# A change to a kernel

A Trainium2 kernel in raw Bass. Each change is traced through the code before it is run; then its result is given, and at the end why.

## The inputs

From the reference program:

~~~python
kernel_name = 'mk_adaln_d4_jaxref_r8_67c218'
~~~

The reference program's inputs, by name, type and shape:

~~~text
L0_attn_u: float32 [1, 2048, 128]
L0_attn_W_in: float32 [128, 2320]
L0_attn_conv_w: float32 [256, 4]
L0_attn_conv_b: float32 [256]
L0_attn_delta_param: float32 [16]
L0_attn_W_gate: float32 [128, 256]
L0_attn_norm_w: float32 [256]
L0_attn_W_out: float32 [256, 128]
L0_ffn_Wg: float32 [8, 128]
L0_ffn_W1: float32 [8, 512, 128]
L0_ffn_b1: float32 [8, 512]
L0_ffn_W2: float32 [8, 128, 512]
L0_ffn_b2: float32 [8, 128]
L0_c: float32 [1, 128]
L0_wmod: float32 [128, 768]
L1_attn_W_write: float32 [128, 128]
L1_attn_W_read: float32 [128, 128]
L1_attn_decay: float32 []
L1_attn_log_alpha: float32 []
L1_ffn_ln_g: float32 [128]
L1_ffn_ln_b: float32 [128]
L1_ffn_bn_g: float32 [128]
L1_ffn_bn_b: float32 [128]
L1_ffn_bn_mean: float32 [128]
L1_ffn_bn_var: float32 [128]
L1_ffn_Wr: float32 [128, 8]
L1_ffn_br: float32 [8]
L1_ffn_W_down: float32 [8, 128, 64]
L1_ffn_b_down: float32 [8, 64]
L1_ffn_W_up: float32 [8, 64, 128]
L1_ffn_b_up: float32 [8, 128]
L1_c: float32 [1, 128]
L1_wmod: float32 [128, 768]
L2_attn_Wq: float32 [8, 128, 128]
L2_attn_bq: float32 [8, 128]
L2_attn_Wk: float32 [8, 128, 128]
L2_attn_bk: float32 [8, 128]
L2_attn_Wv: float32 [8, 128, 128]
L2_attn_bv: float32 [8, 128]
L2_attn_Wo: float32 [8, 128, 128]
L2_attn_bo: float32 [8, 128]
L2_attn_ln1_s: float32 [8, 128]
L2_attn_ln1_b: float32 [8, 128]
L2_attn_Wf1: float32 [8, 128, 512]
L2_attn_bf1: float32 [8, 512]
L2_attn_Wf2: float32 [8, 512, 128]
L2_attn_bf2: float32 [8, 128]
L2_attn_ln2_s: float32 [8, 128]
L2_attn_ln2_b: float32 [8, 128]
L2_ffn_w_gate: float32 [352, 128]
L2_ffn_w_up: float32 [352, 128]
L2_ffn_w_down: float32 [128, 352]
L2_c: float32 [1, 128]
L2_wmod: float32 [128, 768]
L3_attn_W_in: float32 [128, 256]
L3_attn_W_xproj: float32 [128, 128]
L3_attn_W_dt: float32 [64, 128]
L3_attn_b_dt: float32 [128]
L3_attn_W_out: float32 [128, 128]
L3_attn_b_out: float32 [128]
L3_attn_W_res: float32 [128, 32]
L3_attn_A_log: float32 [16]
L3_ffn_gate_w: float32 [16, 128]
L3_ffn_gate_bias: float32 [16]
L3_ffn_Wg: float32 [16, 64, 128]
L3_ffn_Wu: float32 [16, 64, 128]
L3_ffn_Wd: float32 [16, 128, 64]
L3_ffn_Ws_g: float32 [128, 128]
L3_ffn_Ws_u: float32 [128, 128]
L3_ffn_Ws_d: float32 [128, 128]
L3_c: float32 [1, 128]
L3_wmod: float32 [128, 768]
~~~

## The kernel

This version passes the check below. Parts that the changes do not touch are left out, as marked.

~~~python
from contextlib import ExitStack
import numpy as np
import concourse.bass as bass
from concourse import mybir
P = 128
T = 2048
CH = 512
NCH = T // CH
NT = T // P
ALU = mybir.AluOpType
ACT = mybir.ActivationFunctionType
F32 = mybir.dt.float32
AX_X = mybir.AxisListType.X
AX_XY = mybir.AxisListType.XY
class Stage:
# ... lines 16 to 24 left out
    def sb(self, name, *shape):
        return self.ctx.enter_context(self.nc.sbuf_tensor(f"{self.name}_{name}", list(shape), F32))
    def ps(self, name, *shape):
        return self.ctx.enter_context(self.nc.psum_tensor(f"{self.name}_{name}", list(shape), F32))
    def sem(self, name):
        s = self.ctx.enter_context(self.nc.semaphore(f"{self.name}_{name}"))
        self.sems.append(s)
        return s
# ... lines 33 to 36 left out
class Chain:
    def __init__(self, eng, sem):
        self.eng, self.sem, self.n = eng, sem, 0
    def link(self, ins):
        self.n += 1
        ins.then_inc(self.sem, 1)
        self.eng.wait_ge(self.sem, self.n)
def ch(j):
    return slice(j * CH, (j + 1) * CH)
def over(ap, n, axis=1):
    shape = list(ap.shape)
    return ap.unsqueeze(axis).broadcast_to(shape[:axis] + [n] + shape[axis:])
# ... lines 49 to 77 left out
class Constants:
    def __init__(self, tile):
# ... lines 80 to 86 left out
        self.mean, self.ident, self.upto, self.before, self.bits = (q[n] for n in "mean ident upto before bits".split())
        self.head, self.sel8 = q["head"], q["sel8"]
        self.sel_pair, self.rank, self.eps32, self.h0 = (q[n] for n in "sel_pair rank eps32 h0".split())
# ... lines 90 to 92 left out
def load(nc, pairs, name):
    with Stage(nc, name) as st:
        loaded = st.sem("loaded")
# ... lines 96 to 105 left out
def stage_modulation(nc, c, conds, wmods, mod):
    with Stage(nc, "mod") as st:
# ... lines 108 to 114 left out
        loaded, silu, done, step = st.sem("loaded"), st.sem("silu"), st.sem("done"), st.sem("step")
        with nc.Block() as block:
# ... lines 117 to 123 left out
            def _(act):
                act.wait_ge(loaded, 16 * 8)
                nc.scalar.activation(ex[:], cond[:], ACT.Exp, scale=-1.0).then_inc(silu, 1)
            @block.vector
            def _(dve):
# ... lines 129 to 131 left out
                chain.link(nc.vector.reciprocal(ex[:], ex[:]))
# ... lines 133 to 152 left out
def stage_norm(nc, c, name, x, out, gain, shift, eps):
    with Stage(nc, name) as st:
        sq = st.sb("sq", P, T)
        var, root, r2, ve, rstd = [st.sb(n, P, NT) for n in "var root r2 ve rstd".split()]
# ... lines 157 to 159 left out
        mean_done, centered, squared, var_done, var_read, log_done, root_done, step, rstd_done, spread, scaled = [
            st.sem(n) for n in ("mean_done centered squared var_done var_read log_done root_done step rstd_done "
                                "spread scaled").split()]
        with nc.Block() as block:
# ... lines 164 to 182 left out
            def _(act):
# ... lines 184 to 188 left out
                nc.scalar.activation(root[:], var[:], ACT.Ln).then_inc(log_done, 1)
                act.wait_ge(log_done, 1)
                nc.scalar.activation(root[:], root[:], ACT.Exp, scale=-0.5).then_inc(root_done, 1)
# ... lines 192 to 212 left out
def stage_conv(nc, c, h, w_x, conv_w, conv_b, xc):
    with Stage(nc, "conv") as st:
# ... lines 215 to 217 left out
        zeroed, projected, copied, step, summed = [st.sem(n) for n in "zeroed projected copied step summed".split()]
# ... lines 219 to 256 left out
def stage_ssm(nc, c, x, h, xc, w_b, w_c, w_dt, w_gate, w_out, delta, gate):
    with Stage(nc, "ssm") as st:
# ... lines 259 to 267 left out
        z, za, sp_in, sa, se, la, scol, slast, we, es, el = [
            st.sb(n, P, HEADS) for n in "z za sp_in sa se la scol slast we es el".split()]
# ... lines 270 to 276 left out
        start = st.sem("start")
# ... lines 278 to 284 left out
        hc_ready, x_ready, proj, evac, z_ready, sp_a, sp_e, sp_l, dve_step, gate_exp = [
            st.sem(n) for n in "hc_ready x_ready proj evac z_ready sp_a sp_e sp_l dve_step gate_exp".split()]
        scol_done, srow_done, score_done, diff_done, dec_done, mix_done, scol_read, last_read = [
            st.sem(n) for n in "scol_done srow_done score_done diff_done dec_done mix_done scol_read last_read".split()]
        expd, xw_ready, inter_done, state_done, y_done, act_step, normed, rstd_done = [
            st.sem(n) for n in "expd xw_ready inter_done state_done y_done act_step normed rstd_done".split()]
        gate_copied = st.sem("gate_copied")
        mask_done, carry_done = st.sem("mask_done"), st.sem("carry_done")
        y_scaled, turned, turned_read, out_done = [st.sem(n) for n in "y_scaled turned turned_read out_done".split()]
        with nc.Fori(0, NT) as i:
            tok = bass.ds(i * P, P)
            with ExitStack() as banks, nc.Block() as block:
# ... lines 297 to 322 left out
                def _(act):
                    act.wait_ge(gate_copied, 1)
                    nc.scalar.activation(gt[:], gt[:], ACT.Exp, scale=-1.0).then_inc(gate_exp, 1)
                    act.wait_ge(sp_a, 1)
                    nc.scalar.activation(se[:], sa[:], ACT.Exp, scale=-1.0).then_inc(sp_e, 1)
                    act.wait_ge(sp_e, 1)
                    nc.scalar.activation(se[:], se[:], ACT.Ln, bias=c.col("one")).then_inc(sp_l, 1)
# ... lines 330 to 336 left out
                def _(dve):
# ... lines 338 to 354 left out
                    chain.link(nc.vector.reciprocal(gt[:], gt[:]))
# ... lines 356 to 360 left out
            with ExitStack() as banks, nc.Block() as block:
# ... lines 362 to 415 left out
                def _(act):
                    for q in range(4):
                        act.wait_ge(diff_done, q + 1)
                        nc.scalar.activation(dec[:, 4 * q:4 * q + 4], dec[:, 4 * q:4 * q + 4], ACT.Exp).then_inc(dec_done, 1)
                    act.wait_ge(scol_read, 1)
                    nc.scalar.activation(es[:], scol[:], ACT.Exp).then_inc(expd, 1)
                    act.wait_ge(last_read, 4)
                    nc.scalar.activation(el[:], slast[:], ACT.Exp).then_inc(expd, 1)
                    act.wait_ge(last_read, 5)
                    nc.scalar.activation(we[:], we[:], ACT.Exp).then_inc(expd, 1)
# ... lines 426 to 428 left out
                    nc.scalar.activation(rstd[:], ms[:], ACT.Ln, scale=1.0 / 256, bias=c.col("rms_eps")).then_inc(act_step, 1)
                    act.wait_ge(act_step, 2)
                    nc.scalar.activation(rstd[:], rstd[:], ACT.Exp, scale=-0.5).then_inc(rstd_done, 1)
                @block.vector
                def _(dve):
# ... lines 434 to 444 left out
                    def mix(q):
                        g = dec[:, 4 * q:4 * q + 4]
                        dve.wait_ge(dec_done, q + 1)
                        nc.vector.tensor_tensor(g, g, over(c.upto, 4), ALU.mult).then_inc(mask_done, 1)
# ... lines 449 to 475 left out
                    nc.vector.tensor_tensor(carry[:].rearrange("p (q n) -> p q n", q=8),
                                            p_st[:, 0:256].rearrange("p (q n) -> p q n", q=8), over(c.head, 8),
# ... lines 478 to 528 left out
def stage_route(nc, c, name, h, w_router, n, weights, cwt):
    with Stage(nc, name) as st:
        logits = st.sb("logits", P, NT, n)
        cw = st.sb("cw", P, NT, n)
        done, step, weighed, turned = [st.sem(k) for k in "done step weighed turned".split()]
# ... lines 534 to 559 left out
def weights_top2(nc, st, c, logits, cw):
    code, hot1, hot2, left = [st.sb(k, P, NT, 8) for k in "code hot1 hot2 left".split()]
    m1, m2, place, e2, den = [st.sb(k, P, NT) for k in "m1 m2 place e2 den".split()]
    gap_ready, exp_ready = st.sem("gap_ready"), st.sem("exp_ready")
    wide8 = lambda t: t[:].unsqueeze(2).broadcast_to([P, NT, 8])
    def act_program(act):
        act.wait_ge(gap_ready, 1)
        nc.scalar.activation(e2[:], e2[:], ACT.Exp).then_inc(exp_ready, 1)
    def dve_program(dve, chain):
# ... lines 569 to 574 left out
        chain.link(nc.vector.tensor_scalar(den[:], e2[:], 1.0, None, ALU.add))
        chain.link(nc.vector.reciprocal(den[:], den[:]))
        chain.link(nc.vector.tensor_tensor(hot2[:], hot2[:], wide8(e2), ALU.mult))
        chain.link(nc.vector.tensor_tensor(hot1[:], hot1[:], hot2[:], ALU.add))
        return nc.vector.tensor_tensor(cw[:], hot1[:], wide8(den), ALU.mult)
    return dve_program, act_program
def stage_experts_gelu(nc, c, x, h, cwt, w1, b1, w2, b2, gate):
    E, K = 8, 4
    units = [(e, k) for e in range(E) for k in range(K)]
    with Stage(nc, "eg") as st:
# ... lines 585 to 589 left out
        hidden, weight, activated, scaled, summed = [st.sem(n) for n in "hidden weight activated scaled summed".split()]
        with nc.Fori(0, NCH) as j:
            tok = bass.ds(j * CH, CH)
            with nc.Block() as block:
# ... lines 594 to 615 left out
                def _(act):
                    for u, (e, k) in enumerate(units):
# ... lines 618 to 620 left out
                        nc.scalar.activation(act_out[u % 2][:], p_h[u % 3][:], ACT.Gelu,
                                             bias=b1[:, e, k:k + 1]).then_inc(activated, 1)
# ... lines 623 to 635 left out
def weights_grouped(nc, st, c, logits, cw):
    code, scores, biased, hot, left, taken = [st.sb(k, P, NT, 16) for k in "code scores biased hot left taken".split()]
# ... lines 638 to 644 left out
    m, place, total = [st.sb(k, P, NT) for k in "m place total".split()]
    bias = st.bias
    exp_ready = st.sem("exp_ready")
    asked = st.sem("asked")
    def act_program(act):
        act.wait_ge(asked, 1)
        nc.scalar.activation(scores[:], logits[:], ACT.Exp, scale=-1.0).then_inc(exp_ready, 1)
    def groups(t):
        return t[:].rearrange("p t (g e) -> p (t g) e", g=4)
    def dve_program(dve, chain):
# ... lines 655 to 659 left out
        chain.link(nc.vector.reciprocal(scores[:], scores[:]))
        chain.link(nc.vector.tensor_tensor(biased[:], scores[:], over(bias[:], NT), ALU.add))
# ... lines 662 to 680 left out
        chain.link(nc.vector.reciprocal(total[:], total[:]))
# ... lines 682 to 684 left out
def stage_experts_swiglu(nc, c, x, h, cwt, w_g, w_u, w_d, gate):
    U = 9
    with Stage(nc, "es") as st:
# ... lines 688 to 692 left out
        gates, ups, weight, activated, gated, scaled, summed = [
            st.sem(n) for n in "gates ups weight activated gated scaled summed".split()]
# ... lines 695 to 758 left out
def layer3_experts(nc, c, a, mod, x, h):
    m = mod[:, 3]
    stage_norm(nc, c, "n3b", x, h, m[:, 4:5], m[:, 3:4], 1e-5)
    with Stage(nc, "l3f") as st:
# ... lines 763 to 765 left out
        bias = st.sb("bias", P, 16)
        cwt = st.sb("cwt", 16, T)
        load(nc, [(w_router[:], a["L3_ffn_gate_w"]), (bias[:], a["L3_ffn_gate_bias"].partition_broadcast(P)),
# ... lines 769 to 771 left out
        def weights(nc, stage, c, logits, cw):
            stage.bias = bias
# ... lines 774 to 776 left out
def stage_memory(nc, c, x, hp, w_write, w_read, decay, log_alpha, gate):
    with Stage(nc, "mem") as st:
# ... lines 779 to 786 left out
        rt, wt, wtok, v, vg, rg, sc, reads, tmp = [st.sb(n, P, P) for n in "rt wt wtok v vg rg sc reads tmp".split()]
        p_v, p_wt, p_s, p_r, p_m, p_o = [st.ps(f"p_{n}", P, P) for n in "v wt s r m o".split()]
        gamma_made, step = st.sem("gamma_made"), st.sem("step")
        with nc.Block() as block:
            @block.scalar
            def _(act):
                nc.scalar.activation(alpha[:], log_alpha, ACT.Sigmoid)
                nc.scalar.activation(alpha_inv[:], log_alpha, ACT.Sigmoid, scale=-1.0)
                nc.scalar.activation(powers[:, 0:1], decay, ACT.Sigmoid).then_inc(gamma_made, 1)
            @block.vector
            def _(dve):
# ... lines 798 to 810 left out
                chain.link(nc.vector.reciprocal(alpha_inv[:], alpha_inv[:]))
                nc.vector.tensor_tensor(alpha[:], alpha[:], alpha_inv[:], ALU.mult)
        taken, projected, v_read, turned_read, scored, weighed, r_scaled, read_done, reads_copied, mem_done, out_done, mixed = [
            st.sem(n) for n in ("taken projected v_read turned_read scored weighed r_scaled read_done reads_copied "
                                "mem_done out_done mixed").split()]
        with nc.Fori(0, NT) as i:
            tok = bass.ds(i * P, P)
            with nc.Block() as block:
                @block.tensor
                def _(pe):
# ... lines 821 to 825 left out
                    nc.tensor.matmul(p_r[:], memory[:], rg[:], start=True, stop=False)
# ... lines 827 to 842 left out
                def _(dve):
                    nc.vector.tensor_copy(rt[:], hp[:, bass.ds(i * P + 1, P)]).then_inc(taken, 1)
                    dve.wait_ge(taken, 2)
                    nc.vector.tensor_tensor(rg[:], rt[:], from_start, ALU.mult).then_inc(r_scaled, 1)
# ... lines 847 to 862 left out
def stage_adapter(nc, c, x, z, k, gate):
    with Stage(nc, "ad") as st:
        zs, var, zb = st.sb("zs", P, 1), st.sb("var", P, 1), st.sb("zb", P, 1)
        probs, code, hot = st.sb("probs", P, 8), st.sb("code", P, 8), st.sb("hot", P, 8)
        top, nmax, total, place, amount = [st.sb(n, P, 1) for n in "top nmax total place amount".split()]
# ... lines 868 to 874 left out
        step, asked, root, root2, ready, logits, expd, picked, hidden, relued, up, scaled, added = [st.sem(n) for n in (
            "step asked root root2 ready logits expd picked hidden relued up scaled added").split()]
        with nc.Block() as block:
# ... lines 878 to 892 left out
            def _(act):
                nc.scalar.activation(var[:], k["bn_var"][:], ACT.Ln, bias=c.col("ln_eps")).then_inc(root, 1)
                act.wait_ge(root, 1)
                nc.scalar.activation(var[:], var[:], ACT.Exp, scale=-0.5).then_inc(root2, 1)
                act.wait_ge(asked, 1)
                nc.scalar.activation(probs[:], probs[:], ACT.Exp, bias=nmax[:], accum_out=total[:]).then_inc(expd, 1)
                for j in range(NCH):
# ... lines 900 to 902 left out
                    nc.scalar.activation(hid[j][:], p_h[j % 2][:], ACT.Relu, bias=b_down[:]).then_inc(relued, 1)
            @block.vector
            def _(dve):
# ... lines 906 to 916 left out
                chain.link(nc.vector.reciprocal(total[:], total[:]))
# ... lines 918 to 957 left out
def layer1_adapter(nc, c, a, mod, x, h):
    m = mod[:, 1]
    stage_norm(nc, c, "n1b", x, h, m[:, 4:5], m[:, 3:4], 1e-5)
    with Stage(nc, "l1f") as st:
        z = st.sb("z", P, T)
        k = {n: st.sb(n, P, 1) for n in "ln_g ln_b bn_g bn_b bn_mean bn_var".split()}
# ... lines 964 to 973 left out
def stage_linear_attention(nc, c, cur, w):
    with Stage(nc, "la") as st:
# ... lines 976 to 985 left out
        (step, projected, k_low, k_exp, q_low, q_exp, k_used, q_made, v_used, den_ready, log_done, inverted, refined, v_made,
         attended, activated) = [st.sem(n) for n in ("step projected k_low k_exp q_low q_exp k_used q_made v_used den_ready log_done "
                                           "inverted refined v_made attended activated").split()]
        with nc.Block() as block:
# ... lines 990 to 1001 left out
            def _(act):
                nc.scalar.preload_act_table_set("natural_log_exp_and_others")
                for j in range(NCH):
                    act.wait_ge(k_low, j + 1)
                    nc.scalar.activation(lowk[j % 2][:], lowk[j % 2][:], ACT.Exp).then_inc(k_exp, 1)
                    act.wait_ge(q_low, j + 1)
                    nc.scalar.activation(low[:, ch(j)], low[:, ch(j)], ACT.Exp).then_inc(q_exp, 1)
                for j in range(NCH):
                    act.wait_ge(den_ready, j + 1)
                    nc.scalar.activation(inv[:, ch(j)], low[:, ch(j)], ACT.Ln).then_inc(log_done, 1)
                    act.wait_ge(log_done, j + 1)
                    nc.scalar.activation(inv[:, ch(j)], inv[:, ch(j)], ACT.Exp, scale=-1.0).then_inc(inverted, 1)
                for j in range(NCH):
                    act.wait_ge(attended, j + 1)
                    nc.scalar.activation(low[:, ch(j)], p_o[j][:], ACT.Gelu_apprx_tanh, bias=w["bo"]).then_inc(activated, 1)
            @block.vector
            def _(dve):
# ... lines 1019 to 1048 left out
                for j in range(NCH):
                    nc.vector.tensor_scalar(low[:, ch(j)], q[:, ch(j)], total[:, 0:1], 1e-6, ALU.mult, ALU.add).then_inc(den_ready, 1)
# ... lines 1051 to 1061 left out
def stage_feed_forward(nc, c, cur, w):
    units = [(j, k) for j in range(NCH) for k in range(FF)]
    with Stage(nc, "ff") as st:
# ... lines 1065 to 1068 left out
        hidden, activated, summed, out_done, added = [st.sem(n) for n in "hidden activated summed out_done added".split()]
        with nc.Block() as block:
# ... lines 1071 to 1089 left out
            def _(act):
                def finish(j):
# ... lines 1092 to 1094 left out
                    nc.scalar.activation(out[j % 2][:], p_o[j % 2][:], ACT.Gelu_apprx_tanh, bias=w["bf2"]).then_inc(out_done, 1)
                for u, (j, k) in enumerate(units):
# ... lines 1097 to 1099 left out
                    nc.scalar.activation(hid[u % 3][:], p_h[u % 3][:], ACT.Gelu_apprx_tanh,
                                         bias=w["bf1"][:, k:k + 1]).then_inc(activated, 1)
# ... lines 1102 to 1133 left out
def quantize(nc, chain, src, mag, q, pick, scale, inv, sign, rows, blocks):
# ... lines 1135 to 1138 left out
    chain.link(nc.vector.tensor_reduce(scale, by(mag), AX_X, ALU.max))
    chain.link(nc.vector.tensor_scalar(scale, scale, 1.0 / 6.0, 1e-12, ALU.mult, ALU.max))
    chain.link(nc.vector.reciprocal(inv, scale))
# ... lines 1142 to 1150 left out
    return nc.vector.tensor_tensor(by(q), by(q), wide(scale), ALU.mult)
# ... lines 1152 to 1154 left out
def stage_quantize_weights(nc, c, raw_gu, raw_d, wq_gu, wq_d):
    with Stage(nc, "qw") as st:
        N = 8 * P
        mag, q, pick, sign = [st.sb(n, P, N) for n in "mag q pick sign".split()]
        scale, inv = st.sb("scale", P, 64), st.sb("inv", P, 64)
        p_t = [st.ps(f"p_t{b}", P, CH) for b in range(3)]
        step, signed, quantized, turned = [st.sem(n) for n in "step signed quantized turned".split()]
        with nc.Block() as block:
# ... lines 1163 to 1179 left out
            def _(dve):
                chain = Chain(dve, step)
                dve.wait_ge(signed, 1)
                quantize(nc, chain, raw_gu, mag[0:IP, 0:N], q[0:IP, 0:N], pick[0:IP, 0:N], scale[0:IP, 0:64],
# ... lines 1184 to 1189 left out
                quantize(nc, chain, raw_d, mag[:, 0:INTER], q[:, 0:INTER], pick[:, 0:INTER], scale[:, 0:22],
# ... lines 1191 to 1193 left out
def stage_fp4_mlp(nc, c, x, h, wq_gu, wq_d, gate):
    G = 4
    with Stage(nc, "fp4") as st:
        ht, mag, q, pick, sign = [st.sb(n, P, G * P) for n in "ht mag q pick sign".split()]
        scale, inv = st.sb("scale", P, 32), st.sb("inv", P, 32)
# ... lines 1199 to 1202 left out
        hmag, hq, hpick, hsign = [st.sb(n, P, G * INTER) for n in "hmag hq hpick hsign".split()]
        hscale, hinv = st.sb("hscale", P, G * 22), st.sb("hinv", P, G * 22)
        hqt = st.sb("hqt", IP, G, IK, P)
        step, sliced, turned, copied, signed, quantized, q_turned, q_copied = [st.sem(n) for n in (
            "step sliced turned copied signed quantized q_turned q_copied").split()]
        proj_g, proj_u, silu_done, hid_made, hsigned, hquantized, h_turned, h_copied, out_done = [st.sem(n) for n in (
            "proj_g proj_u silu_done hid_made hsigned hquantized h_turned h_copied out_done").split()]
        with nc.Fori(0, NCH) as j:
            tok = bass.ds(j * CH, CH)
            with ExitStack() as banks, nc.Block() as block:
# ... lines 1213 to 1243 left out
                def _(dve):
                    chain = Chain(dve, step)
                    nc.vector.tensor_copy(hsl[:].rearrange("p g n -> p (g n)"), h[:, tok]).then_inc(sliced, 1)
                    dve.wait_ge(turned, 1)
                    nc.vector.tensor_copy(ht[:], p_t[:].rearrange("p g n -> p (g n)")).then_inc(copied, 1)
                    dve.wait_ge(copied, 1)
                    dve.wait_ge(signed, 1)
                    quantize(nc, chain, ht[:], mag[:], q[:], pick[:], scale[:], inv[:], sign[:], P, 32).then_inc(quantized, 1)
                    dve.wait_ge(q_turned, 1)
                    nc.vector.tensor_copy(qt[:], p_q[:]).then_inc(q_copied, 1)
                    for g in range(G):
                        dve.wait_ge(silu_done, g + 1)
                        dve.wait_ge(proj_u, g + 1)
                        nc.vector.tensor_tensor(hid[:, g], sg[:, g], p_u[g % 2][:, 0:INTER], ALU.mult).then_inc(hid_made, 1)
                    dve.wait_ge(hid_made, G)
                    dve.wait_ge(hsigned, 1)
                    quantize(nc, chain, hid[:].rearrange("p g n -> p (g n)"), hmag[:], hq[:], hpick[:], hscale[:], hinv[:],
                             hsign[:], P, G * 22).then_inc(hquantized, 1)
                    dve.wait_ge(hquantized, 1)
            with ExitStack() as banks, nc.Block() as block:
                p_h = [banks.enter_context(nc.psum_tensor(f"fp4_p_h{g}", [IP, IK, P], F32)) for g in range(G)]
                p_o = banks.enter_context(nc.psum_tensor("fp4_p_o", [P, CH], F32))
                @block.tensor
                def _(pe):
                    for g in range(G):
                        for k in range(IK):
                            at = g * INTER + k * IP
                            last = nc.tensor.transpose(p_h[g][:, k], hq[:, at:at + IP], c.ident)
                        last.then_inc(h_turned, 1)
                    pe.wait_ge(h_copied, G)
                    for k in range(IK):
                        last = nc.tensor.matmul(p_o[:].rearrange("p (g n) -> p g n", g=G), wq_d[:, k], hqt[:, :, k],
                                                start=(k == 0), stop=(k == IK - 1))
                    last.then_inc(out_done, 1)
                @block.vector
                def _(dve):
                    for g in range(G):
                        dve.wait_ge(h_turned, g + 1)
                        nc.vector.tensor_copy(hqt[:, g], p_h[g][:]).then_inc(h_copied, 1)
                    dve.wait_ge(out_done, 1)
                    nc.vector.scalar_tensor_tensor(out=x[:, tok], in0=p_o[:], scalar=gate, in1=x[:, tok],
                                                   op0=ALU.mult, op1=ALU.add)
            st.zero_semaphores()
def layer2_fp4(nc, c, a, mod, x, h):
    m = mod[:, 2]
    stage_norm(nc, c, "n2b", x, h, m[:, 4:5], m[:, 3:4], 1e-5)
    with Stage(nc, "l2f") as st:
        raw_gu, raw_d = st.sb("raw_gu", IP, 8, P), st.sb("raw_d", P, INTER)
        wq_gu, wq_d = st.sb("wq_gu", P, 2 * INTER), st.sb("wq_d", IP, IK, P)
        load(nc, [(raw_gu[:, 0:4], a["L2_ffn_w_gate"].rearrange("(k p) n -> p k n", p=IP)),
                  (raw_gu[:, 4:8], a["L2_ffn_w_up"].rearrange("(k p) n -> p k n", p=IP)),
                  (raw_d[:], a["L2_ffn_w_down"])], "l2f_load")
        stage_quantize_weights(nc, c, raw_gu[:].rearrange("p k n -> p (k n)"), raw_d[:], wq_gu[:], wq_d[:])
        stage_fp4_mlp(nc, c, x, h, wq_gu, wq_d, m[:, 5:6])
SN = 16
SC = 32
NCHUNK = T // SC
AT_EXP = 13
MADE_AHEAD = 10
FILLERS = 3
def stage_scan(nc, c, dt_sb, dtx, y_out, tab, a_neg):
    with Stage(nc, "scan") as st:
        rows = [st.sb(f"rows{b}", P, SC, 4, 32) for b in range(2)]
        drive = [st.sb(f"drive{b}", P, SC, 2, 32) for b in range(2)]
        expo = st.sb("expo", P, SC, SN)
# ... lines 1309 to 1315 stand in the diff
        power = st.sb("power", P, 2, SN, 2)
        pairs = st.sb("pairs", P, 2, 64)
        carr = [st.ps(f"carr{b}", P, 512) for b in range(2)]
        to_act, to_act2, in_act, to_dve, to_dve2, to_dve3 = [
# ... lines 1320 to 1329 stand in the diff
         lm2_ready, lmag_ready, lv_ready, rv_ready, csq_ready, lc_ready, w_in, mag_ready, lg_ready, lgd_ready,
         smag_ready, ug_in, e2s_ready, v_ready, vsq_ready, v2_ready, vm_ready, dots_ready, al_ready, xam_ready,
         c2_ready, cdot_ready, w_ready, units_ready, un_ready, cross_ready, p_ready, s_ready, gu_ready, ug_ready,
         den_ready, rec_ready, zeroed) = [st.sem(n) for n in (
             "rows_in dt_a alpha am_made drive_made y_prod y_sum begun h_ready carrier t2_ready lm1_ready "
             "lm2_ready lmag_ready lv_ready rv_ready csq_ready lc_ready w_in mag_ready lg_ready lgd_ready "
             "smag_ready ug_in e2s_ready v_ready vsq_ready v2_ready vm_ready dots_ready al_ready xam_ready "
             "c2_ready cdot_ready w_ready units_ready un_ready cross_ready p_ready s_ready gu_ready ug_ready "
             "den_ready rec_ready zeroed").split()]
        def load_rows(sp, t0, b):
            sp.dma_start(rows[b][:], tab[t0:t0 + SC, :, :].partition_broadcast(P)).then_inc(rows_in, 16)
        quarter = lambda k: slice(k * (SC // 4), (k + 1) * (SC // 4))
        half = lambda k: slice(k * (SC // 2), (k + 1) * (SC // 2))
        def dt_times_a(t0, k):
            n = SC // 2
            return nc.vector.tensor_tensor(
                expo[:, half(k)], dt_sb[:, t0 + k * n:t0 + (k + 1) * n].unsqueeze(2).broadcast_to([P, n, SN]),
                over(a_neg[:], n), ALU.mult)
        def make_drive(t0, b, r):
            return nc.vector.scalar_tensor_tensor(
                out=drive[b][:, r].rearrange("p k n -> p (k n)"), in0=rows[b][:, r, 1:3].rearrange("p k n -> p (k n)"),
                scalar=dtx[:, t0 + r:t0 + r + 1], in1=eps64[:].rearrange("p k n -> p (k n)"), op0=ALU.mult, op1=ALU.add)
        def make_am(b, n, k):
            scale, bias = ((-0.25, 1.25), (-1.0, 1.0))[n]
            return nc.scalar.activation(am[b][:, half(k), n], expo[:, half(k)], ACT.Copy, scale=scale, bias=bias)
        def times_c(b, k):
            return nc.vector.tensor_tensor(prod[:, quarter(k)], rows[b][:, quarter(k), 3, :],
                                           hist[b][:, quarter(k)].rearrange("p t c n -> p t (c n)"), ALU.mult)
        def sum_y(t0, k):
            q = SC // 4
            return nc.vector.tensor_reduce(y_out[:, t0 + k * q:t0 + (k + 1) * q], prod[:, quarter(k)], AX_X, ALU.add)
        with nc.Block() as block:
            @block.sync
            def _(sp):
                load_rows(sp, 0, 0)
            @block.scalar
            def _(act):
                nc.scalar.preload_act_table_set("natural_log_exp_and_others")
                act.wait_ge(dt_a, 2)
                nc.scalar.activation(expo[:], expo[:], ACT.Exp).then_inc(alpha, 1)
                act.wait_ge(alpha, 1)
                for n in range(2):
                    for k in range(2):
                        make_am(0, n, k).then_inc(am_made, 1)
            @block.vector
            def _(dve):
                for k in range(2):
                    dt_times_a(0, k).then_inc(dt_a, 1)
                nc.vector.memset(zrc, 0.0).then_inc(begun, 1)
                nc.vector.memset(pairs[:], 0.0).then_inc(begun, 1)
                nc.vector.memset(eps64[:], 0.0).then_inc(begun, 1)
                dve.wait_ge(begun, 3)
                nc.vector.tensor_copy(eps64[:, 0], c.eps32).then_inc(begun, 1)
                nc.vector.tensor_copy(eps64[:, 1, SN:2 * SN], c.eps32[:, 0:SN]).then_inc(begun, 1)
                nc.vector.memset(rows[1][:], 0.0).then_inc(begun, 1)
                nc.vector.memset(rec[:], 1.01).then_inc(begun, 1)
                nc.vector.memset(hist[1][:], 0.0).then_inc(zeroed, 1)
                dve.wait_ge(zeroed, 1)
                nc.vector.tensor_copy(hist[1][:, SC - 1].rearrange("p c n -> p (c n)"), c.h0).then_inc(begun, 1)
                dve.wait_ge(begun, 8)
                dve.wait_ge(rows_in, 16)
                for r in range(SC):
                    make_drive(0, 0, r).then_inc(drive_made, 1)
        st.zero_semaphores()
        with nc.Block() as block:
            @block.sync
            def _(sp):
                for m in range(NCHUNK - 1):
                    sp.wait_ge(y_prod, 4 * m + 4)
                    load_rows(sp, (m + 1) * SC, (m + 1) % 2)
                sp.wait_ge(rows_in, 16 * (NCHUNK - 1))
            @block.tensor
            def _(pe):
                for s in range(T):
                    b, r = (s - 1) // SC % 2, (s - 1) % SC
                    nc.tensor.matmul(carr[s % 2][:, 0:32], c.mean, c.eps32, start=True, stop=False)
                    if s:
                        pe.wait_ge(h_ready, s)
                    nc.tensor.matmul(carr[s % 2][:, 0:32], c.mean, hist[b][:, r].rearrange("p c n -> p (c n)"),
                                     start=False, stop=True).then_inc(carrier, 1)
            @block.scalar
            def _(act):
                for s in range(T):
                    m, r = divmod(s, SC)
                    if s:
                        act.wait_ge(rec_ready, s)
                    nc.scalar.activation(t2[:], rec[:], ACT.Square, bias=-1.0).then_inc(t2_ready, 1)
                    act.wait_ge(t2_ready, s + 1)
                    nc.scalar.activation(lm1, t2[:], ACT.Ln, bias=1e-8).then_inc(lm1_ready, 1)
                    act.wait_ge(lm1_ready, s + 1)
                    nc.scalar.activation(lm2, lm1, ACT.Exp, scale=0.5).then_inc(lm2_ready, 1)
                    act.wait_ge(lm2_ready, s + 1)
                    nc.scalar.activation(lmag, lm2, ACT.Ln, bias=1e-8).then_inc(lmag_ready, 1)
                    act.wait_ge(carrier, s + 1)
                    nc.scalar.activation(flat(csq), carr[s % 2][:, 0:32], ACT.Square).then_inc(csq_ready, 1)
                    act.wait_ge(v2_ready, s + 1)
                    nc.scalar.activation(lv, v2, ACT.Ln).then_inc(lv_ready, 1)
                    act.wait_ge(c2_ready, s + 1)
                    nc.scalar.activation(lc, c2, ACT.Ln).then_inc(lc_ready, 1)
                    act.wait_ge(lv_ready, s + 1)
                    nc.scalar.activation(rv, lv, ACT.Exp, scale=-0.5).then_inc(rv_ready, 1)
                    act.wait_ge(lc_ready, s + 1)
                    nc.scalar.activation(odd(zrc), lc, ACT.Exp, scale=-0.5).then_inc(w_in, 1)
                    act.wait_ge(w_ready, s + 1)
                    nc.scalar.activation(mag, odd(w), ACT.Exp).then_inc(mag_ready, 1)
                    if r in (AT_EXP, AT_EXP + 1) and m + 1 < NCHUNK:
                        k = r - AT_EXP
                        act.wait_ge(dt_a, 2 * m + k + 1)
                        nc.scalar.activation(expo[:, half(k)], expo[:, half(k)], ACT.Exp).then_inc(alpha, 1)
                    if AT_EXP + 2 <= r < AT_EXP + 6 and m + 1 < NCHUNK:
                        n, k = divmod(r - AT_EXP - 2, 2)
                        act.wait_ge(alpha, 2 * m + k + 1)
                        make_am((m + 1) % 2, n, k).then_inc(am_made, 1)
                    act.wait_ge(s_ready, 2 * s + 1)
                    nc.scalar.activation(lg, odd(s_floor), ACT.Ln, bias=1e-8).then_inc(lg_ready, 1)
                    act.wait_ge(s_ready, 2 * s + 2)
                    nc.scalar.activation(lgd, odd(s_dir), ACT.Ln, bias=1e-36).then_inc(lgd_ready, 1)
                    act.wait_ge(lg_ready, s + 1)
                    nc.scalar.activation(smag, lg, ACT.Exp, scale=0.5).then_inc(smag_ready, 1)
                    act.wait_ge(lgd_ready, s + 1)
# ... lines 1450 to 1455 stand in the diff
                flat4 = lambda t: t[:].rearrange("p k c n -> p (k c) n")
                for s in range(T):
                    m, r = divmod(s, SC)
                    b = m % 2
                    h_in = hist[(s - 1) // SC % 2][:, (s - 1) % SC]
                    if s and r == 0:
                        dve.wait_ge(drive_made, SC * m)
                        dve.wait_ge(am_made, 4 * m)
                    if s:
                        dve.wait_ge(h_ready, s)
                    nc.vector.tensor_tensor(flat(v), h_in.rearrange("p c n -> p (c n)"), c.eps32,
                                            ALU.add).then_inc(v_ready, 1)
                    dve.wait_ge(v_ready, s + 1)
                    nc.vector.tensor_tensor(vsq[:], v[:], v[:], ALU.mult).then_inc(vsq_ready, 1)
                    nc.vector.tensor_tensor(vm[:].rearrange("p k c n -> p k (c n)"), over(flat(v), 2),
                                            drive[b][:, r], ALU.mult).then_inc(vm_ready, 1)
                    dve.wait_ge(vsq_ready, s + 1)
                    nc.vector.tensor_tensor(v2, vsq[:, 0], vsq[:, 1], ALU.add).then_inc(v2_ready, 1)
                    dve.wait_ge(vm_ready, s + 1)
                    nc.vector.tensor_tensor(dots[:, 1], vm[:, :, 0], vm[:, :, 1], ALU.add).then_inc(dots_ready, 1)
                    dve.wait_ge(lmag_ready, s + 1)
                    nc.vector.tensor_tensor(power[:, :, :, 1], am[b][:, r], over(lmag, 2),
                                            ALU.mult).then_inc(al_ready, 1)
                    dve.wait_ge(al_ready, s + 1)
                    nc.vector.tensor_tensor(xam[:], rows[b][:, r, 0, :].rearrange("p (c n) -> p c n", c=2),
                                            over(power[:, 1, :, 1], 2), ALU.mult).then_inc(xam_ready, 1)
                    dve.wait_ge(csq_ready, s + 1)
                    nc.vector.tensor_tensor(c2, csq[:, 0], csq[:, 1], ALU.add).then_inc(c2_ready, 1)
                    dve.wait_ge(xam_ready, s + 1)
                    nc.vector.tensor_tensor(flat(cdot), carr[s % 2][:, 0:32], flat(xam), ALU.mult).then_inc(cdot_ready, 1)
                    dve.wait_ge(dots_ready, 2 * s + 1)
                    nc.vector.scalar_tensor_tensor(out=dots[:, 0], in0=v[:], scalar=-1e-10, in1=dots[:, 1],
                                                   op0=ALU.mult, op1=ALU.add).then_inc(dots_ready, 1)
                    dve.wait_ge(cdot_ready, s + 1)
                    nc.vector.tensor_tensor(power[:, 0, :, 0], cdot[:, 0], cdot[:, 1], ALU.add).then_inc(w_in, 1)
                    dve.wait_ge(w_in, 2 * s + 2)
                    nc.vector.tensor_tensor_scan(w, zrc, pl_aml[:, 0], 0.0, ALU.mult, ALU.add).then_inc(w_ready, 1)
                    dve.wait_ge(rv_ready, s + 1)
                    nc.vector.tensor_tensor(flat4(units), flat4(dots), over(rv, 4), ALU.mult).then_inc(units_ready, 1)
                    nc.vector.tensor_tensor(un[:], v[:], over(rv, 2), ALU.mult).then_inc(un_ready, 1)
                    dve.wait_ge(units_ready, s + 1)
                    nc.vector.tensor_tensor(pairs[:, :, 33:64:2], units[:, :, 1], units[:, :, 1],
                                            ALU.mult).then_inc(cross_ready, 1)
                    dve.wait_ge(mag_ready, s + 1)
                    for k in range(2):
                        twice = pairs[:, k, 1:63].rearrange("p (j r) -> p j r", j=2)[:, :, 0:31:2]
                        nc.vector.tensor_tensor(twice, over(mag, 2), over(units[:, k, 0], 2), ALU.add).then_inc(p_ready, 1)
                    dve.wait_ge(p_ready, 2 * s + 1)
                    nc.vector.tensor_tensor_scan(s_floor, pairs[:, 0, 0:32], pairs[:, 0, 32:64], 0.0, ALU.mult,
                                                 ALU.add).then_inc(s_ready, 1)
                    dve.wait_ge(p_ready, 2 * s + 2)
                    nc.vector.tensor_tensor_scan(s_dir, pairs[:, 1, 0:32], pairs[:, 1, 32:64], 0.0, ALU.mult,
                                                 ALU.add).then_inc(s_ready, 1)
                    nc.vector.tensor_tensor(gu[:], un[:], over(mag, 2), ALU.mult).then_inc(gu_ready, 1)
                    dve.wait_ge(gu_ready, s + 1)
                    nc.vector.tensor_tensor(flat(g), flat(gu), drive[b][:, r, 0], ALU.add).then_inc(ug_in, 1)
                    kind, k = divmod(r, 4)
                    if kind == 0:
                        times_c(1 - b, k).then_inc(y_prod, 1)
                    if kind == 1:
                        dve.wait_ge(y_prod, 4 * m + k + 1)
                        sum_y(m * SC, k).then_inc(y_sum, 1)
                    if m + 1 < NCHUNK:
                        if r in (8, 9):
                            if m:
                                dve.wait_ge(am_made, 4 * m)
                            dt_times_a((m + 1) * SC, r - 8).then_inc(dt_a, 1)
                        if r >= MADE_AHEAD:
                            if r == MADE_AHEAD:
                                dve.wait_ge(rows_in, 16 * m + 16)
# ... lines 1526 to 1537 stand in the diff
                for k in range(4):
                    if k == 0:
                        dve.wait_ge(h_ready, T)
                    times_c(1, k).then_inc(y_prod, 1)
                for k in range(4):
                    dve.wait_ge(y_prod, 4 * NCHUNK + k + 1)
                    sum_y(T, k).then_inc(y_sum, 1)
def stage_resonant_inputs(nc, c, h, w_in, w_rbc, w_lr, w_dt, b_dt, x_in, sz, dt_sb, dtx, tab):
    with Stage(nc, "ri") as st:
        low = [st.sb(f"low{b}", 64, CH) for b in range(2)]
        sp_in, sp_a = st.sb("sp_in", P, T), st.sb("sp_a", P, T)
        z, z2 = st.sb("z", P, T), st.sb("z2", P, T)
        rbc = st.sb("rbc", P, NT, 128)
        sq = st.sb("sq", P, NT, 32)
        n2 = st.sb("n2", P, NT, 16)
        zero = st.sb("zero", SC, 128)
        (projected, silu_done, low_done, low_copied, dt_done, in_ready, abs_ready, exp_done, rbc_done,
         rbc_read, step, n2_ready, ln_ready, rn_ready, zeroed, rows_ready, stored) = [st.sem(n) for n in (
             "projected silu_done low_done low_copied dt_done in_ready abs_ready exp_done rbc_done "
             "rbc_read step n2_ready ln_ready rn_ready zeroed rows_ready stored").split()]
        with ExitStack() as banks, nc.Block() as block:
            p_p = [banks.enter_context(nc.psum_tensor(f"ri_p{b}", [P, CH], F32)) for b in range(8)]
            @block.tensor
            def _(pe):
                for k in range(2):
                    for j in range(NCH):
                        nc.tensor.matmul(p_p[k * NCH + j][:], w_in[:, k * P:(k + 1) * P], h[:, ch(j)],
                                         start=True, stop=True).then_inc(projected, 1)
            @block.scalar
            def _(act):
                for k, to in enumerate((x_in, sz)):
                    for j in range(NCH):
                        act.wait_ge(projected, k * NCH + j + 1)
                        nc.scalar.activation(to[:, ch(j)], p_p[k * NCH + j][:], ACT.Silu)
        with ExitStack() as banks, nc.Block() as block:
            p_l, p_d, p_r = [[banks.enter_context(nc.psum_tensor(f"ri_p{n}{b}", [P, CH], F32)) for b in range(2)]
                             for n in "ldr"]
            @block.tensor
            def _(pe):
                for j in range(NCH):
                    b = j % 2
                    if j >= 2:
                        pe.wait_ge(low_copied, j - 1)
                    nc.tensor.matmul(p_l[b][0:64, :], w_lr, x_in[:, ch(j)], start=True, stop=True).then_inc(low_done, 1)
                    pe.wait_ge(low_copied, j + 1)
                    if j >= 2:
                        pe.wait_ge(in_ready, j - 1)
                    nc.tensor.matmul(p_d[b][:], w_dt, low[b][:], start=True, stop=True).then_inc(dt_done, 1)
                    if j >= 2:
                        pe.wait_ge(rbc_read, j - 1)
                    for q in range(4):
                        t = 4 * j + q
                        last = nc.tensor.matmul(p_r[b][:, q * 128:(q + 1) * 128], x_in[:, t * P:(t + 1) * P], w_rbc,
                                                start=True, stop=True)
                    last.then_inc(rbc_done, 1)
            @block.scalar
            def _(act):
                nc.scalar.preload_act_table_set("natural_log_exp_and_others")
                for j in range(NCH):
                    act.wait_ge(low_done, j + 1)
                    if j >= 2:
                        act.wait_ge(dt_done, j - 1)
                    nc.scalar.activation(low[j % 2][:], p_l[j % 2][0:64, :], ACT.Copy).then_inc(low_copied, 1)
                for j in range(NCH):
                    act.wait_ge(abs_ready, j + 1)
                    nc.scalar.activation(sp_a[:, ch(j)], sp_a[:, ch(j)], ACT.Exp, scale=-1.0).then_inc(exp_done, 1)
                act.wait_ge(n2_ready, 1)
                nc.scalar.activation(n2[:], n2[:], ACT.Ln).then_inc(ln_ready, 1)
                act.wait_ge(ln_ready, 1)
                nc.scalar.activation(n2[:], n2[:], ACT.Exp, scale=-0.5).then_inc(rn_ready, 1)
            @block.vector
            def _(dve):
                chain = Chain(dve, step)
                nc.vector.memset(zero[:], 0.0).then_inc(zeroed, 1)
# ... lines 1612 to 1624 left out
                chain.link(nc.vector.tensor_tensor(res, res, over(c.eps32, NT), ALU.add))
# ... lines 1626 to 1630 left out
                chain.link(nc.vector.reciprocal(z[:], z[:]))
# ... lines 1632 to 1649 left out
            def _(sp):
                rows = tab.rearrange("t k n -> t (k n)")
                sp.wait_ge(zeroed, 1)
# ... lines 1653 to 1656 left out
def stage_resonant_output(nc, c, x, y, sz, w_out, b_out, gate):
    with Stage(nc, "ro") as st:
# ... lines 1659 to 1661 left out
        gated, out_done, biased = [st.sem(n) for n in "gated out_done biased".split()]
# ... lines 1663 to 1677 left out
def layer3_resonance(nc, c, a, mod, x, h):
    m = mod[:, 3]
    stage_norm(nc, c, "n3a", x, h, m[:, 1:2], m[:, 0:1], 1e-5)
    with Stage(nc, "l3a") as st:
# ... lines 1682 to 1685 left out
        a_neg = st.sb("a_neg", P, SN)
# ... lines 1687 to 1691 left out
        a_exp = st.sem("a_exp")
# ... lines 1693 to 1695 left out
        with nc.Block() as block:
            @block.scalar
            def _(act):
                nc.scalar.activation(a_neg[:], a_neg[:], ACT.Exp).then_inc(a_exp, 1)
# ... lines 1700 to 1709 left out
def program(nc, a, layers=range(8)):
    with Stage(nc, "top") as st:
# ... lines 1712 to 1717 left out
        stored = st.sem("stored")
# ... lines 1719 to 1784 left out
~~~

## The check

Each version is built for the chip and then run in the instruction-level simulator with its race detector on. The run must end, and the outputs must be finite and agree with the reference within bounds. A version can fail by a data race, a semaphore race, a deadlock, NaN or inf, wrong values, a read of memory that it has not written, or a refusal by the build. The simulator fills memory that was never written with NaN and refuses most reads of bytes that still belong to an earlier tile. The race detector takes semaphore waits and drains, with what follows from them, as order. Queue order serves between TensorE's matmuls and transposes, except in the row-tile case below; on another engine it does not order a compute instruction's write after an earlier compute instruction's read, whatever the distance. It also counts as data races, when nothing orders them, two engines on one PSUM bank and 32-partition quadrant, reads included; two matmuls from different row tiles of one tiling mode into one bank and quadrant; and two Pool instructions in which different Q7 cores both read or both write the same 16 partitions, the cores being counted from each operand's start partition. A wait on an engine's compute instruction covers its earlier compute instructions. Most reads of SBUF or PSUM bytes last written under another tensor's name are refused, padding included.

## Change 1, to the kernel above

~~~diff
--- before.py
+++ after.py
@@ -1309,7 +1309,7 @@
         am = [st.sb(f"am{b}", P, SC, 2, SN) for b in range(2)]
         hist = [st.sb(f"hist{b}", P, SC, 2, SN) for b in range(2)]
         prod = st.sb("prod", P, SC, 32)
-        rec, t2, den = [st.sb(n, P, SN) for n in "rec t2 den".split()]
+        rec, t2 = [st.sb(n, P, SN) for n in "rec t2".split()]
         v, vsq, csq, xam, cdot, un, gu, g, ug = [st.sb(n, P, 2, SN) for n in "v vsq csq xam cdot un gu g ug".split()]
         eps64 = st.sb("eps64", P, 2, 32)
         vm, dots, units = [st.sb(n, P, 2, 2, SN) for n in "vm dots units".split()]
@@ -1320,10 +1320,10 @@
             st.ps(n, P, 512) for n in "to_act to_act2 in_act to_dve to_dve2 to_dve3".split()]
         c2, w, s_floor = to_act[:, 0:SN], to_act[:, 32:64], to_act[:, 64:96]
         v2, s_dir = to_act2[:, 0:SN], to_act2[:, 32:64]
-        lm1, lm2, lv, lc, lg, lgd, smag = (in_act[:, k * SN:(k + 1) * SN] for k in range(7))
+        lm1, lm2, lv, lc, lg, lgd, smag, e2s, lden = (in_act[:, k * SN:(k + 1) * SN] for k in range(9))
         zrc, mag = to_dve[:, 0:32], to_dve[:, 32:48]
         lmag, rg = to_dve2[:, 0:SN], to_dve2[:, SN:2 * SN]
-        rv, e2s = to_dve3[:, 0:SN], to_dve3[:, SN:2 * SN]
+        rv = to_dve3[:, 0:SN]
         odd = lambda tile: tile.rearrange("p (n k) -> p n k", k=2)[:, :, 1]
         flat = lambda t: t[:].rearrange("p c n -> p (c n)")
         (rows_in, dt_a, alpha, am_made, drive_made, y_prod, y_sum, begun, h_ready, carrier, t2_ready, lm1_ready,
@@ -1450,6 +1450,10 @@
                     nc.scalar.activation(rg, lgd, ACT.Exp, scale=-0.5).then_inc(ug_in, 1)
                     act.wait_ge(smag_ready, s + 1)
                     nc.scalar.activation(e2s, smag, ACT.Exp, scale=-2.0).then_inc(e2s_ready, 1)
+                    act.wait_ge(e2s_ready, s + 1)
+                    nc.scalar.activation(lden, e2s, ACT.Ln, scale=0.5, bias=0.5).then_inc(den_ready, 1)
+                    act.wait_ge(den_ready, s + 1)
+                    nc.scalar.activation(rec[:], lden, ACT.Exp, scale=-1.0).then_inc(rec_ready, 1)
             @block.vector
             def _(dve):
                 pl_aml = power[:].rearrange("p j n k -> p j (n k)")
@@ -1526,12 +1530,8 @@
                             first, last = ((q - MADE_AHEAD) * SC // (SC - MADE_AHEAD) for q in (r, r + 1))
                             for q in range(first, last):
                                 make_drive((m + 1) * SC, 1 - b, q).then_inc(drive_made, 1)
-                    dve.wait_ge(e2s_ready, s + 1)
-                    nc.vector.tensor_scalar(den[:], e2s, 0.5, 0.5, ALU.mult, ALU.add).then_inc(den_ready, 1)
                     dve.wait_ge(ug_in, 2 * s + 2)
                     nc.vector.tensor_tensor(ug[:], g[:], over(rg, 2), ALU.mult).then_inc(ug_ready, 1)
-                    dve.wait_ge(den_ready, s + 1)
-                    nc.vector.reciprocal(rec[:], den[:]).then_inc(rec_ready, 1)
                     dve.wait_ge(rec_ready, s + 1)
                     nc.vector.scalar_tensor_tensor(out=hist[b][:, r], in0=over(rec[:], 2), scalar=-1.0, in1=ug[:],
                                                    op0=ALU.add, op1=ALU.mult).then_inc(h_ready, 1)
~~~

### Trace

1. Hunks in diff order.
   - 1309: `den` (SBUF, `[P, 16]`) disappears; `rec` and `t2` stay.
   - 1320: `e2s` moves from `to_dve3[:, 16:32]` to `in_act[:, 112:128]`. A new `lden` takes `in_act[:, 128:144]`. `rv` is now alone in `to_dve3`.
   - 1450: ScalarE gains a wait on `e2s_ready`, an Ln into `lden` that increments `den_ready`, a wait on `den_ready`, and an Exp into `rec` that increments `rec_ready`.
   - 1526: VectorE loses the `e2s_ready` wait, the `tensor_scalar` into `den`, the `den_ready` wait and the `reciprocal` into `rec`. The waits `ug_in` and `rec_ready`, and the writes of `ug` and `hist`, stay.

2. Shapes and space. `in_act` is `[P, 512]` fp32, one 2 KiB bank. Nine pieces of 16 end at column 144, so nothing leaves the bank. The generator `range(9)` yields nine values for the nine names on the left. SBUF only shrinks.

3. Does `in_act` now mix two engines? The printed users of `lm1, lm2, lv, lc, lg, lgd, smag` are all ScalarE activations. `e2s` was read by VectorE, but that read is removed; its new reader is the ScalarE Ln. `lden` is written and read by ScalarE. One engine owns the bank, so a collision has no second party.

4. First writes of the new names. At s=0, `e2s` is written by the Exp of `smag`, then `act.wait_ge(e2s_ready, s + 1)` waits for 1, then Ln reads it. `lden` is written there, `act.wait_ge(den_ready, s + 1)` waits for 1, and Exp reads it. At s=700 the values are 701 for both; at s=2047 both are 2048. Each semaphore has one increment per step from ScalarE only. No read precedes its write.

5. Values. `e2s` is exp(-2·smag). Ln receives 0.5·e2s + 0.5, which is the old `den`. Exp with scale -1.0 gives 1/den. For nonnegative `smag` the argument lies between 0.5 and 1, so neither function meets a special value. The Trainium skill puts exp and ln together in `natural_log_exp_and_others`, the set preloaded. The table error of exp is on the order of 1e-5 relative, and `rec - 1` may amplify it when `smag` is small. The check's bound is not printed, so some numerical risk remains.

6. Is `bias=0.5` a legal operand? The scan already passes float biases `-1.0`, `1e-8` and `1e-36` to Square and Ln. Whether the builder needs each constant set up beforehand rests on omitted lines; nothing printed shows 0.5 being refused. The activation output `rec[:]` is SBUF fp32 and its input is PSUM, both allowed on ScalarE.

7. Can the ScalarE write of `rec` at step s overtake VectorE's read at step s-1? VectorE's `hist` instruction of s-1 increments `h_ready` to s. VectorE waits for s before `v`, and later makes `v2` and raises `v2_ready` to s+1. ScalarE passes `act.wait_ge(v2_ready, s + 1)` long before the new Exp. For s=1: `hist` of step 0 gives `h_ready`=1, then `v2_ready`=2, then ScalarE may go on. Its own read by Square is covered by `act.wait_ge(t2_ready, s + 1)`. For s=0 the initial `memset` of `rec` is in the preceding block and was waited for by `begun`. These reads are all behind a wait.

8. Does the new loop of waits close on itself? VectorE at step s waits on `rec_ready` ≥ s+1. ScalarE reaches that after `s_ready` 2s+2, raised by VectorE earlier in the same step. `ug_in` needs 2s+2: `g` from VectorE and `rg` from ScalarE, one each per step. ScalarE's next Square waits for `rec_ready` ≥ s+1, now its own finished Exp. The chunk work of `expo` and `am` stands between `mag` and `lg` in ScalarE's program, and its waits concern VectorE work at r=8, 9, earlier than r=13. No cycle appears.

9. Removed VectorE waits and what each carried. The `e2s_ready` wait ordered the read of `e2s`, which is gone from VectorE. The `den_ready` wait ordered `den` before `reciprocal`. In the old order VectorE issued:
   - `tensor_tensor(ug[:], ...)` incrementing `ug_ready`,
   - `dve.wait_ge(den_ready, s + 1)`,
   - `reciprocal(rec[:], den[:])` incrementing `rec_ready`,
   - `dve.wait_ge(rec_ready, s + 1)`,
   - the `hist` instruction.
   The `reciprocal` was a VectorE instruction issued after `ug`. A wait on it therefore covered the completion of `ug` too.

10. What covers `ug` now? After the change VectorE issues: wait `ug_in` ≥ 2s+2; write `ug`, increment `ug_ready`; wait `rec_ready` ≥ s+1; then `scalar_tensor_tensor(out=hist[b][:, r], in0=over(rec[:], 2), ..., in1=ug[:], ...)`. The semaphore `rec_ready` is now raised by ScalarE. The question is whether ScalarE's Exp into `rec` follows `ug` in any way.

11. Tracing s=0. ScalarE's path to `rec_ready`=1 is `s_ready` ≥ 1, `s_ready` ≥ 2, `lg_ready`, `lgd_ready`, `smag_ready`, `e2s_ready`, `den_ready`. The latest VectorE instruction among these is the `s_dir` scan, issued before `gu`, `g` and `ug`. Nothing on ScalarE waits on `ug_ready`, and no printed wait anywhere names it. `rec_ready` can be 1 while `ug` is in flight, or before `ug` is issued. The wait then passes with no ordering on `ug`.

12. Does the VectorE queue close this? The Trainium skill states that VectorE's DRAIN does not make a same-engine read-after-write safe: a following instruction with no semaphore has been measured reading the tail of its predecessor's output stale. Here `ug` is written across 32 columns and the next VectorE instruction reads all 32. The wait between them concerns another engine's work. The diff shows every line of this region, so no hidden wait on `ug_ready` fits between them.

13. Are other RAW pairs broken too? `g` into `ug` is still behind `ug_in` ≥ 2s+2, which needs g's increment. The next `ug` write follows the `h_ready` wait on the previous `hist`. `rv` in `to_dve3` is next written after `v2_ready` of the new step, which follows `h_ready` and so the old reads. Only the write and read of `ug` remain open, at all 2048 steps.

14. Weighing. The unordered pair on `ug` is present from s=0 on every schedule, because no chain of waits connects its write and read. Wrong values from approximation and a refusal of the 0.5 bias are both less supported. The forecast is a data race on `ug` between VectorE's `tensor_tensor` and the `scalar_tensor_tensor` into `hist`.

Verdict before the run: it fails with a data race (chance of passing: 5 in 100).

### Result

The version failed with a data race.

~~~text
RaceCondition: Single-core race (core 0)
READ(scan_ug) without proper synchronization with prior op WRITE(scan_ug) which is DVE instruction #2461, but this READ is only synchronized with DVE instructions through #2459.
Prior Instruction I-81231 : DVE TensorTensor wait:S[scan_ug_in]>=2 out=[dt.float32@scan_ug_set:[[32, 128], [1, 32]]] in=[dt.float32@scan_g_set:[[32, 128], [1, 32]], dt.float32@scan_to_dve2_set+16:[[512, 128], [0, 2], [1, 16]]] op=AluOpType.mult  update:S[scan_ug_ready]++1
Current Instruction I-81233 : DVE TensorScalarPtr wait:S[scan_rec_ready]>=1 out=[dt.float32@scan_hist0_set:[[1024, 128], [1, 32]]] in=[dt.float32@scan_rec_set:[[16, 128], [0, 2], [1, 16]], -1, dt.float32@scan_ug_set:[[32, 128], [1, 32]]] op0=AluOpType.add reverse0=False op1=AluOpType.mult reverse1=False apply_transpose=False is_tensor_scalar_addr=False is_scalar_tensor_tensor=True is_tensor_tensor_scan=False negate_second_output=False  update:S[scan_h_ready]++1
~~~

## Trying a fix

Steps 9 to 12 found it. I-81231 is the `tensor_tensor` into `ug`, DVE instruction #2461; I-81233 reads `ug` for `hist` behind `scan_rec_ready` >= 1, which ScalarE now raises and which orders DVE only through #2459. A repair can supply a wait on `ug_ready`, already incremented once a step.

~~~diff
--- before.py
+++ after.py
@@ -1533,4 +1533,5 @@
                     dve.wait_ge(ug_in, 2 * s + 2)
                     nc.vector.tensor_tensor(ug[:], g[:], over(rg, 2), ALU.mult).then_inc(ug_ready, 1)
+                    dve.wait_ge(ug_ready, s + 1)
                     dve.wait_ge(rec_ready, s + 1)
                     nc.vector.scalar_tensor_tensor(out=hist[b][:, r], in0=over(rec[:], 2), scalar=-1.0, in1=ug[:],
~~~

The write of `ug` raises `ug_ready` to s + 1, and the new wait asks for just that before `hist` reads it. The increment stands ahead of the wait on the same engine, so no deadlock arises. The wait on `rec_ready` still orders `rec`. What remains is a second fault hidden so far: a refusal of `bias=0.5` is ruled out by the run, but the amplified error of the Ln and Exp tables in `rec - 1` over 2048 steps is not. Chance of passing: 80 in 100.

The patched version failed with a data race.

~~~text
PsumBankConflict: PSUM bank conflict (core 0): Activation WRITE(scan_to_dve2) and the earlier DVE READ(scan_to_dve2) both use PSUM bank 6, partitions 0-31, and nothing orders them: the earlier instruction is DVE instruction #2461 and engine Activation is only synchronized with DVE instructions through #2457. Two engines may not access one 2048-byte PSUM bank within the same 32-partition quadrant at the same time, reads included and whether or not their bytes overlap (here partitions 0-127 on DVE and 0-127 on Activation): the bank is one single-ported RAM per partition and the hardware does not arbitrate. On trn2 the NEFF runs to completion and NRT reports TRAINIUM_NC_ERROR_TYPE_PSUM_COLLISION (NRT_EXEC_COMPLETED_WITH_ERR, code 1004), a colliding read can return corrupted data and a colliding Activation or DVE write is mostly dropped; measured for every pairing of a PE write, an Activation read or write and a DVE read or write in one block, clean across quadrants and across banks. Order the two with a semaphore wait, or put them on different banks. (neuron-cc's scheduler fences such p
~~~

### A second try, on top of the first

The race on `ug` is gone; a second fault that it hid now shows. DVE #2461 is still the `ug` instruction of step 0, which reads `rg` from `to_dve2`, bank 6. The Activation write there is step 1's Exp or Ln into that bank; the Ln into `lmag` is the one that comes next. ScalarE knows DVE only through #2457, the `s_dir` scan behind `s_ready` >= 2; `gu`, `g` and `times_c` are #2458 to #2460. Before the change, `act.wait_ge(rec_ready, s)` waited for VectorE's `reciprocal`, issued after `ug`. Now ScalarE raises `rec_ready` itself, so the wait covers no VectorE work; step 7 checked `rec` alone. A repair can make ScalarE wait for the previous `ug`. `ug_ready` >= s beside the old wait restores that order for every later write of the step.

~~~diff
--- before.py
+++ after.py
@@ -1414,4 +1414,5 @@
                     if s:
                         act.wait_ge(rec_ready, s)
+                        act.wait_ge(ug_ready, s)
                     nc.scalar.activation(t2[:], rec[:], ACT.Square, bias=-1.0).then_inc(t2_ready, 1)
                     act.wait_ge(t2_ready, s + 1)
~~~

At step s the count s means that `ug` of step s-1 has finished, so `lmag` cannot meet its read of `rg`. No cycle arises: that `ug` needs only `g` and `rg` of step s-1, both made before this wait. The next increment needs `rg` of step s, which ScalarE issues after the wait, so the semaphore does not race. The other banks are covered by `v2_ready` or `s_ready`. The error of `rec` through the tables remains the main risk. Chance of passing: 82 in 100.

The patched version passed the check.

The pass confirms both waits together. It does not test either alone, and the patched version was not run on a chip.

The patch cures both faults and keeps the change whole. It gives up the overlap of the previous `ug` with `t2`, `lm1` and `lm2`; by the code, the second wait could stand just before `lmag`.

Corrections:
- "orders DVE only through #2459": `rec_ready` reaches #2457; `ug_in` supplies #2459.
- "both made before this wait": `g` may still be in flight. It needs nothing that ScalarE issues after this wait, so there is still no cycle.
- "covered by `v2_ready` or `s_ready`": `carrier` covers the `carr` banks, and `in_act` is ScalarE's alone.

## Why change 1 failed

Two rules decide the case. The Trainium skill's page on VectorE perf modes says that consecutive VectorE instructions do not make a read-after-write safe without a semaphore. Its PSUM page says that two engines may not access one bank and 32-partition quadrant at the same time, reads and disjoint columns included, so `lmag` and `rg` in `to_dve2` need an order between them.

Before the change both rested on one instruction. VectorE's `reciprocal` was issued after `ug` and raised `rec_ready`. VectorE's wait on it protected the read of `ug`, and ScalarE's wait on it at the next step protected the read of `rg`.

A chip has no guarantee of the order on `ug` either: the first page reports stale tails measured on trn2 for consecutive VectorE pairs with no semaphore. Here the wait for ScalarE's `rec` may give `ug` time to finish, but it does not order it. This kernel itself was not run there.

The trace in hindsight. The forecast was right, and steps 9 to 11 decided it.

Step 8 is false in one phrase, "its waits concern VectorE work at r=8, 9": of those waits only `dt_a` does, while `act.wait_ge(alpha, 2 * m + k + 1)` waits on ScalarE's own Exp. No cycle follows from it.

Step 13 is false where it says that only the write and read of `ug` remain open. ScalarE's write of `lmag` and VectorE's read of `rg` were open too. The first message stopped at `ug`; the run of the first try reported this pair.

The doubts of steps 5 and 6, on accuracy and on `bias=0.5`, are settled for this check by the patched version, which keeps both activations unchanged. Both doubts had rested on unprinted bounds or omitted lines.

To carry over. When the producer of a waited value moves to another engine, list what every old wait on it covered besides that value, on both engines: an instruction issued earlier on the old engine, such as `ug`, may lose its only ordering before the next read of its output on VectorE, and before ScalarE's next write to the PSUM bank that it reads.
